# A change to a kernel

A Trainium2 kernel in raw Bass. Each change is traced through the code before it is run; then its result is given, and at the end why.

## The inputs

The reference program's inputs, by name, type and shape:

~~~text
L0_attn_a_x: float32 [2, 512, 256]
L0_attn_a_block_values: float32 [128, 64, 64, 16]
L0_attn_a_cols: int32 [128]
L0_attn_a_rows: int32 [128]
L0_attn_b_Wq: float32 [2048, 256]
L0_attn_b_Wk: float32 [512, 256]
L0_attn_b_Wv: float32 [512, 256]
L0_attn_b_Wo: float32 [256, 2048]
L0_attn_b_q_scale: float32 [128]
L0_attn_b_k_scale: float32 [128]
L0_ffn_gate_w: float32 [16, 256]
L0_ffn_w13: float32 [16, 352, 256]
L0_ffn_w2: float32 [16, 256, 176]
L0_ffn_sw13: float32 [704, 256]
L0_ffn_sw2: float32 [256, 352]
~~~

## The kernel

This version passes the check below. Parts that the changes do not touch are left out, as marked.

~~~python
from contextlib import ExitStack
import concourse.bass as bass
from concourse import mybir
F32 = mybir.dt.float32
F32R = mybir.dt.float32r
BF16 = mybir.dt.bfloat16
I32 = mybir.dt.int32
ALU = mybir.AluOpType
ACT = mybir.ActivationFunctionType
AX_X = mybir.AxisListType.X
P = 128
B, C, D = 2, 512, 256
NT = B * C // P
GC = C // P
KH = D // P
NBLK, BS, KS = 128, 64, 16
NCB = C // BS
NST = KS // 2
HO = BS // 2
XPITCH = 272
NE, EI, TOPK = 16, 176, 6
NRT = NE * EI // P
SI = 2 * EI
SHARED = (SI - 2 * P, P, P)
NSH = len(SHARED)
NTILE = NSH + NRT
HALF = B * C // 2
HT = NT // 2
NH, NKV, HD = 16, 4, 128
REP = NH // NKV
NU = B * REP
NQ = C // P
POFF = [P * (j * (j + 1) // 2) for j in range(NQ + 1)]
TOFF = [P * sum(NQ - i for i in range(k)) for k in range(NQ + 1)]
FIRST_W2 = KH * 2 * SHARED[0]
LN_EPS = 1e-5
QK_EPS = 1e-6
MASKED = -1e30
def keep_busy(t, pm, bank, count):
    for _ in range(count):
        t.matmul(bank[:], pm["zeros"][:, 0:P], pm["zeros"][:], start=True, stop=True)
def layernorm_factors(tag, cm, pm):
    stats, moments, var_eps, rstd, X = (pm[n] for n in ("stats", "moments", "var_eps", "rstd", "X"))
    s = {n: cm(f"{tag}_{n}") for n in ("stats_done", "moments_done", "var_ready", "rstd_ready")}
    def statistics(v, tiles):
        for t in tiles:
            v.bn_stats(stats[:, t, :], X[:, t, :]).then_inc(s["stats_done"], 1)
    def variances(v, half, count):
        part = slice(half * HT, half * HT + HT)
        v.wait_ge(s["stats_done"], count)
        for t in range(half * HT, half * HT + HT):
            v.bn_aggr(moments[:, t, :], stats[:, t, :]).then_inc(s["moments_done"], 1)
        v.wait_ge(s["moments_done"], half * HT + HT)
        v.tensor_scalar(var_eps[:, part], moments[:, part, 1], LN_EPS, None, ALU.add).then_inc(s["var_ready"], 1)
    def powers(g, half):
        part = slice(half * HT, half * HT + HT)
# ... lines 57 to 59 left out
    return dict(statistics=statistics, variances=variances, powers=powers, rstd_ready=s["rstd_ready"])
def layernorm_engines(tag, factors, early, busy, ctx, nc, cm, pm, ps):
    sb = lambda n, s, d: ctx.enter_context(nc.sbuf_tensor(f"{tag}_{n}", s, d))
# ... lines 63 to 66 left out
    X = pm["X"]
    def vector(v, between=None):
        def normalize(half):
            v.wait_ge(factors["rstd_ready"], half + 1)
            for t in range(half * HT, half * HT + HT):
                v.tensor_scalar(xn[:, t, :], X[:, t, :], moments[:, t, 0:1], rstd[:, t:t + 1],
                                ALU.subtract, ALU.mult).then_inc(s["xn_ready"], 1)
        def low_half(half):
            for kh in range(KH):
# ... lines 76 to 78 left out
                v.tensor_tensor(xt_lo[:, kh, dst], ps[4 + b][:], xt_hi[:, kh, dst].bitcast(F32),
                                ALU.subtract).then_inc(s["xt_lo_done"], 1)
        normalize(0)
        if not early:
# ... lines 83 to 104 left out
            a.activation(xt_hi[:, kh, half * HALF:half * HALF + HALF], ps[4 + b][:], ACT.Copy)\
             .then_inc(s["xt_hi_done"], 1)
    return xt_hi, xt_lo, s["xt_hi_done"], s["xt_lo_done"], dict(vector=vector, tensor=tensor, scalar=scalar)
def conv_phase(nc, cm, pm, ps, ins, wconv, following, prefetch):
    with ExitStack() as ctx:
        sb = lambda n, s, d: ctx.enter_context(nc.sbuf_tensor(f"cv_{n}", s, d))
        x_dup = sb("x_dup", [P, B, NCB, D], F32)
        xc_hi, xc_lo = sb("xc_hi", [P, NCB, B, XPITCH], F32R), sb("xc_lo", [P, NCB, B, XPITCH], F32R)
        raw = [sb(f"raw{i}", [P, HO * P], F32) for i in range(4)]
        ws_hi = [sb(f"ws_hi{i}", [P, NCB * NCB, BS], F32R) for i in range(2)]
        ws_lo = [sb(f"ws_lo{i}", [P, NCB * NCB, BS], F32R) for i in range(2)]
        colrow = sb("colrow", [P, 2], I32)
        colrow_f = sb("colrow_f", [P, 2], F32)
        pair = sb("pair", [P, 1], F32)
        high = sb("high", [P, 1], F32)
        pair_iota, pair_iota_f = sb("pair_iota", [P, NCB * NCB], I32), sb("pair_iota_f", [P, NCB * NCB], F32)
        onehot = sb("onehot", [P, NCB * NCB], F32)
        ones = pm["ones"]
        zeros = pm["zeros"]
        any_high = sb("any_high", [1, 1], I32)
        stats, moments = sb("stats", [P, B * NCB, 6], F32), sb("moments", [P, B * NCB, 2], F32)
        var_eps, rstd = sb("var_eps", [P, B * NCB], F32), sb("rstd", [P, B * NCB], F32)
        s = {n: cm(f"cv_{n}") for n in (
            "x_in", "zeros_ready", "ones_ready", "xd_in", "cr_in", "iota_done", "const_done", "cr_conv", "pair_part", "pair_ready", "onehot_ready",
            "count_ready", "flag_ready", "stats_done", "moments_done", "var_ready", "rstd_ready", "xn_ready",
            "pads_ready", "xc_hi_done", "xc_lo_done", "summed", "ws_hi_done", "ws_lo_done", "ws_free", "conv_done",
            "x_added")}
        raw_in = [cm(f"cv_raw_in{i}") for i in range(4)]
        PARTS = (4, 2, 2, 2)
        first_in = [[cm(f"cv_first_in{i}_{q}") for q in range(n)] for i, n in enumerate(PARTS)]
        X = pm["X"]
        block = ctx.enter_context(nc.Block())
        WARM = 32
        BANKS = 4
        LAST_ORDER = (2, 3, 0, 1)
        OB = HO // BANKS
        @block.sync
        def _(sp):
            sp.dma_start(colrow[:, 0:1], ins["cols"].rearrange("(n a) -> n a", a=1)).then_inc(s["cr_in"], 16)
            sp.dma_start(colrow[:, 1:2], ins["rows"].rearrange("(n a) -> n a", a=1)).then_inc(s["cr_in"], 16)
            for b in range(B):
                for k in range(2):
                    sp.dma_start(x_dup[k * BS:(k + 1) * BS, b, :, :],
                                 ins["x"][b].rearrange("(c i) t -> i c t", i=BS)).then_inc(s["xd_in"], 16)
            for h in range(4):
                n = HO * P // PARTS[h]
                for q in range(PARTS[h]):
                    part = slice(q * n, (q + 1) * n)
                    sp.dma_start(raw[h][:, part], wconv[h][:, part]).then_inc(first_in[h][q], 16)
            with sp.Fori(1, NST // 2) as i:
                for h in range(4):
                    sp.wait_ge(s["summed"], i * 4 * BANKS + (h - 4 + 1) * BANKS)
                    sp.dma_start(raw[h][:], wconv[bass.ds(i * 4 + h, 1)].rearrange("a n f -> (a n) f"))\
                      .then_inc(raw_in[h], 16)
            sp.dma_start(X[:], ins["x"].rearrange("b (g p) t -> p (b g) t", p=P)).then_inc(s["x_in"], 16)
            prefetch[0](sp)
        @block.scalar
        def _(a):
            def round_input(b, k):
                a.wait_ge(s["pads_ready"], 2)
                a.wait_ge(s["xn_ready"], NCB * (b + 1))
                lo = KS - 1 - k
                a.activation(xc_hi[k * BS:(k + 1) * BS, :, b, lo:lo + D], x_dup[k * BS:(k + 1) * BS, b, :, :],
                             ACT.Copy).then_inc(s["xc_hi_done"], 1)
            def round_stage(st, slot, banks=range(2 * BANKS)):
                if 0 in banks:
                    a.wait_ge(s["ws_free"], st + 1)
                for q in banks:
                    a.wait_ge(s["summed"], st * 2 * BANKS + q + 1)
                    h, bk = divmod(q, BANKS)
                    o0 = h * HO + bk * OB
                    a.activation(ws_hi[slot][:, :, o0:o0 + OB].rearrange("p c o -> p o c"),
                                 ps[bk][:].rearrange("p (o c) -> p o c", o=OB), ACT.Copy)\
                     .then_inc(s["ws_hi_done"], 1)
            round_stage(0, 0, range(0, 4))
            round_input(0, 0)
            round_stage(0, 0, range(4, 5))
            round_input(0, 1)
            round_stage(0, 0, range(5, 7))
            round_input(1, 0)
            round_stage(0, 0, range(7, 8))
            round_stage(1, 1, range(0, 1))
            round_input(1, 1)
            round_stage(1, 1, range(1, 8))
            with a.Fori(1, NST // 2) as i:
                for u in range(2):
                    round_stage(i * 2 + u, u)
        def split_input(engine, b, k):
            lo = KS - 1 - k
            engine.wait_ge(s["xc_hi_done"], 2 * b + k + 1)
            engine.tensor_tensor(xc_lo[k * BS:(k + 1) * BS, :, b, lo:lo + D], x_dup[k * BS:(k + 1) * BS, b, :, :],
                                 xc_hi[k * BS:(k + 1) * BS, :, b, lo:lo + D].bitcast(F32),
                                 ALU.subtract).then_inc(s["xc_lo_done"], 1)
        @block.gpsimd
        def _(g):
            g.iota(pair_iota[:], pattern=[[1, NCB * NCB]], base=0, channel_multiplier=0).then_inc(s["iota_done"], 1)
            g.memset(pm["minus_half"][:], -0.5).then_inc(s["const_done"], 1)
            g.memset(pm["ident"][:], 0.0).then_inc(s["const_done"], 1)
            g.memset(pm["ident_b"][:], 0.0).then_inc(s["const_done"], 1)
            g.memset(pm["causal"][:], 0.0).then_inc(s["const_done"], 1)
            for x in (xc_hi, xc_lo):
                g.memset(x[:, :, :, 0:KS - 1].bitcast(F32), 0.0).then_inc(s["pads_ready"], 1)
            g.wait_ge(s["const_done"], 4)
            for m in (pm["ident"], pm["ident_b"]):
                g.affine_select(out=m[:], in_=m[:], compare_op=ALU.not_equal, fill=1.0, base=0,
                                pattern=[[-1, P]], channel_multiplier=1)
            g.affine_select(out=pm["causal"][:], in_=pm["causal"][:], compare_op=ALU.is_ge, fill=MASKED, base=0,
                            pattern=[[-1, P]], channel_multiplier=1)
            for b in range(B):
                part = slice(b * NCB, (b + 1) * NCB)
                g.wait_ge(s["var_ready"], b + 1)
                g.tensor_tensor(rstd[:, part], var_eps[:, part], pm["minus_half"][:, part], ALU.pow)\
                 .then_inc(s["rstd_ready"], 1)
            g.wait_ge(s["rstd_ready"], B)
            for b in range(B):
                split_input(g, b, 1)
            g.wait_ge(s["xc_lo_done"], 2 * B)
            following["powers"](g, 0)
        @block.vector
        def _(v):
            v.memset(zeros[:], 0.0).then_inc(s["zeros_ready"], 1)
            v.memset(ones[:], 1.0).then_inc(s["ones_ready"], 1)
            v.wait_ge(s["cr_in"], 32)
            v.tensor_copy(colrow_f[:], colrow[:]).then_inc(s["cr_conv"], 1)
            v.wait_ge(s["iota_done"], 1)
            v.tensor_copy(pair_iota_f[:], pair_iota[:]).then_inc(s["cr_conv"], 1)
            v.wait_ge(s["cr_conv"], 2)
            v.scalar_tensor_tensor(out=pair[:], in0=colrow_f[:, 0:1], scalar=float(NCB), in1=colrow_f[:, 1:2],
                                   op0=ALU.mult, op1=ALU.add).then_inc(s["pair_part"], 1)
            v.tensor_tensor(high[:], colrow_f[:, 0:1], colrow_f[:, 1:2], ALU.max).then_inc(s["pair_part"], 1)
            v.wait_ge(s["pair_part"], 2)
            v.tensor_scalar(onehot[:], pair_iota_f[:], pair[:, 0:1], None, ALU.is_equal).then_inc(s["onehot_ready"], 1)
            v.tensor_scalar(high[:], high[:], float(NCB // 2), None, ALU.is_ge).then_inc(s["pair_ready"], 1)
            v.wait_ge(s["count_ready"], 1)
            v.tensor_scalar(any_high[:], ps[0][0:1, 0:1], 0.5, None, ALU.is_ge).then_inc(s["flag_ready"], 1)
            def low_stage(st, slot, banks=range(2 * BANKS)):
                for q in banks:
                    v.wait_ge(s["ws_hi_done"], st * 2 * BANKS + q + 1)
                    h, bk = divmod(q, BANKS)
                    o0 = h * HO + bk * OB
                    v.tensor_tensor(ws_lo[slot][:, :, o0:o0 + OB].rearrange("p c o -> p o c"),
                                    ps[bk][:].rearrange("p (o c) -> p o c", o=OB),
                                    ws_hi[slot][:, :, o0:o0 + OB].bitcast(F32).rearrange("p c o -> p o c"),
                                    ALU.subtract).then_inc(s["ws_lo_done"], 1)
            v.wait_ge(s["xd_in"], 64)
            for b in range(B):
                tiles = range(b * NCB, (b + 1) * NCB)
                for n in tiles:
                    v.bn_stats(stats[:, n, :], x_dup[:, b, n % NCB, :]).then_inc(s["stats_done"], 1)
                for n in tiles:
                    v.wait_ge(s["stats_done"], n + 1)
                    v.bn_aggr(moments[:, n, :], stats[:, n, :]).then_inc(s["moments_done"], 1)
                v.wait_ge(s["moments_done"], (b + 1) * NCB)
                part = slice(b * NCB, (b + 1) * NCB)
                v.tensor_scalar(var_eps[:, part], moments[:, part, 1], LN_EPS, None, ALU.add)\
                 .then_inc(s["var_ready"], 1)
            low_stage(0, 0, range(3))
            for b in range(B):
                v.wait_ge(s["rstd_ready"], b + 1)
                for c in range(NCB):
                    n = b * NCB + c
                    v.tensor_scalar(x_dup[:, b, c, :], x_dup[:, b, c, :], moments[:, n, 0:1], rstd[:, n:n + 1],
                                    ALU.subtract, ALU.mult).then_inc(s["xn_ready"], 1)
                low_stage(0, 0, range(3 + b, 4 + b))
            low_stage(0, 0, range(5, 6))
            split_input(v, 0, 0)
            low_stage(0, 0, range(6, 8))
            split_input(v, 1, 0)
            low_stage(1, 1)
            with v.Fori(1, NST // 2) as i:
                for u in range(2):
                    low_stage(i * 2 + u, u)
            v.wait_ge(s["x_in"], 16)
            for n, r in enumerate(LAST_ORDER):
                v.wait_ge(s["conv_done"], n + 1)
                dst = X[:].rearrange("p (b g) t -> p g b t", b=B)[:, r]
                v.tensor_tensor(dst, dst, ps[4 + r][:].rearrange("p (b t) -> p b t", b=B), ALU.add)\
# ... lines 282 to 287 left out
        def _(t):
            t.wait_ge(s["zeros_ready"], 1)
            def open_accumulators(steps):
                for n in steps:
                    t.matmul(ps[4 + n % GC][:], zeros[:, 0:P], zeros[:], start=n < GC, stop=False)
            open_accumulators(range(2 * GC))
            t.wait_ge(s["pair_ready"], 1)
            t.wait_ge(s["ones_ready"], 1)
            t.matmul(ps[0][0:1, 0:1], high[:, 0:1], ones[:, 0:1], start=True, stop=True).then_inc(s["count_ready"], 1)
            open_accumulators(range(2 * GC, WARM))
            t.sem_inc(s["ws_free"], 2)
            def sum_blocks(st, slot, use, first):
                for h in range(2):
                    if use is not None:
                        t.wait_ge(raw_in[2 * slot + h], 16 * use)
                    for bk in range(BANKS):
                        if use is None:
                            t.wait_ge(first_in[2 * slot + h][bk * PARTS[2 * slot + h] // BANKS], 16)
                        if not (first and h == 0):
                            t.wait_ge(s["ws_lo_done"], st * 2 * BANKS + (h - 1) * BANKS + bk + 1)
                        for o in range(OB):
                            w0 = (bk * OB + o) * P
                            m = t.matmul(ps[bk][:, o * NCB * NCB:(o + 1) * NCB * NCB],
                                         raw[2 * slot + h][:, w0:w0 + P], onehot[:], start=True, stop=True)
                        m.then_inc(s["summed"], 1)
            def products(slot, c, r, tap):
                w = c * NCB + 2 * r
                hi, lo = (x[:, c, :, bass.ds(tap, D)] for x in (xc_hi, xc_lo))
                w_hi, w_lo = (x[slot][:, w:w + 2, :].rearrange("p c o -> p (c o)") for x in (ws_hi, ws_lo))
                for lhs, rhs in ((w_hi, hi), (w_lo, hi), (w_hi, lo)):
                    t.matmul(ps[4 + r][:], lhs, rhs, start=False, stop=False)
            def convolve(st, slot, last=False):
                t.wait_ge(s["ws_lo_done"], (st + 1) * 2 * BANKS)
                with t.If(flag != 0):
                    for c in range(NCB):
                        for r in range(GC):
                            if c >= NCB // 2 or r >= GC // 2:
                                products(slot, c, r, st * 2)
                if not last:
                    for c in range(NCB // 2):
                        for r in range(GC // 2):
                            products(slot, c, r, st * 2)
                else:
                    for r in LAST_ORDER:
                        if r < GC // 2:
                            for c in range(NCB // 2):
                                products(slot, c, r, st * 2)
                        t.matmul(ps[4 + r][:], zeros[:, 0:P], zeros[:], start=False,
                                 stop=True).then_inc(s["conv_done"], 1)
            t.wait_ge(s["onehot_ready"], 1)
            t.wait_ge(s["flag_ready"], 1)
            sum_blocks(0, 0, None, True)
            sum_blocks(1, 1, None, False)
            flag = t.value_load(any_high[0:1, 0:1], min_val=0, max_val=1)
            t.wait_ge(s["xc_lo_done"], 2 * B)
            with t.Fori(0, NST // 2 - 1) as i:
                for u in range(2):
                    convolve(i * 2 + u, u)
                    t.sem_inc(s["ws_free"], 1)
                    sum_blocks(i * 2 + u + 2, u, i + 1, False)
            for u in range(2):
                convolve(NST - 2 + u, u, last=u == 1)
            keep_busy(t, pm, ps[1], 8)
def ffn_phase(nc, cm, pm, ps, ins, tag, factors, early, prefetched, following, prefetch, out):
    with ExitStack() as ctx:
        sb = lambda n, s, d: ctx.enter_context(nc.sbuf_tensor(f"{tag}_{n}", s, d))
        xt_hi, xt_lo, xt_hi_done, xt_done, ln = layernorm_engines(tag, factors, early, (8, 4), ctx, nc, cm, pm, ps)
        WC = KH * 2 * P
# ... lines 356 to 367 left out
        NEP = NE + 2
# ... lines 369 to 377 left out
        LOGITS_T, LOGITS, TOKEN_WEIGHTS = 0, 2, 3
        LOGITS_COPIED, EXPONENTS = 0, 3
        SHIFTED = 2
        w_in = [cm(f"{tag}_w_in{i}") for i in range(2)]
        X = pm["X"]
        pg, pu, py = ps[0:4:2], ps[1:4:2], ps[4:8]
        block = ctx.enter_context(nc.Block())
        @block.sync
        def _(sp):
            def load(m, slot, w13, w2, rows):
                sp.dma_start(wraw[slot][:, 0:KH * 2 * rows], w13).then_inc(w_in[slot], 16)
                sp.dma_start(wraw[slot][0:rows, WC:WC + D], w2).then_inc(w_in[slot], 16)
            r0 = SHARED[0]
            for m in range(1, NSH):
                rows = SHARED[m]
                load(m, m % 2, ins[f"sw13_{m}"], ins["sw2"][r0:r0 + rows, :], rows)
                r0 += rows
            if prefetch is not None:
                sp.wait_ge(s["w2_lo_done"], 1)
                prefetch[0](sp)
            with sp.Fori(0, NRT // 2) as i:
                for u in range(2):
                    sp.wait_ge(s["w2_lo_done"], i * 2 + (NSH + u - 1))
                    load(None, (NSH + u) % 2, ins["w13"][bass.ds(i * 2 + u, 1)].rearrange("a p f -> (a p) f"),
                         ins["w2"][bass.ds(i * 2 + u, 1)].rearrange("a p f -> (a p) f"), P)
            if out is not None:
                for q in range(4):
                    sp.wait_ge(s["x_added"], q + 1)
                    b, g0 = divmod(2 * q, GC)
                    sp.dma_start(out[b].rearrange("(g p) t -> p g t", p=P)[:, g0:g0 + 2, :],
                                 X[:, 2 * q:2 * q + 2, :]).then_inc(s["out_done"], 16)
                sp.wait_ge(s["out_done"], 64)
# ... lines 410 to 413 left out
        def columns(part):
            return (slice(0, HALF), 0) if part is None else (slice(part * HALF // 2, (part + 1) * HALF // 2), part)
# ... lines 416 to 537 left out
            def spread(x, n=NE):
                return x[:].unsqueeze(2).to_broadcast([P, NT, n])
# ... lines 540 to 715 left out
def attention_phase(nc, cm, pm, ps, ins, factors, prefetched, following, prefetch):
    with ExitStack() as ctx:
        sb = lambda n, s, d: ctx.enter_context(nc.sbuf_tensor(f"at_{n}", s, d))
        xt_hi, xt_lo, _, xt_done, ln = layernorm_engines("at", factors, False, (8, 9), ctx, nc, cm, pm, ps)
        GW = (REP + 2) * HD
# ... lines 721 to 746 left out
        X = pm["X"]
# ... lines 748 to 750 left out
        S_BANK = ((0, 0), (0, P), (1, 0), (2, 0))
        QSUM_COL = 3 * P
        Q_BANK, T_BANK, O_BANK = 3, 4, 7
        Y_BANKS = {False: (4, 5, 6, 7), True: (3, 0, 6, 7)}
        KV_BANK = (3, 0, 1, 2)
        T_CUTS = (0, TOFF[1], TOFF[2], TOFF[4])
        block = ctx.enter_context(nc.Block())
        def steps_of(k):
            return (k if k < NU else None, k - 1 if 1 <= k <= NU else None, k - 2 if 2 <= k <= NU else None,
                    k + 1 if k + 1 < NU else None)
        @block.sync
        def _(sp):
            sp.dma_start(raw_q, ins["wqkv"][0].rearrange("p (k f) -> p k f", k=KH)[:, :, 0:REP * HD])\
              .then_inc(s["w_in"], 16)
            sp.dma_start(scales[:, 0:1], ins["q_scale"].rearrange("(d a) -> d a", a=1)).then_inc(s["scale_in"], 16)
            sp.dma_start(scales[:, 1:2], ins["k_scale"].rearrange("(d a) -> d a", a=1)).then_inc(s["scale_in"], 16)
            sp.dma_start(oraw[:], ins["wo"][0]).then_inc(s["o_in"], 16)
            sp.wait_ge(s["wkv_lo_done"], 1)
            prefetch[0](sp)
            with sp.Fori(1, NKV) as g:
                sp.wait_ge(s["wq_lo_done"], g)
                sp.dma_start(wraw[:], ins["wqkv"][bass.ds(g, 1)].rearrange("a p f -> (a p) f")).then_inc(s["w_in"], 16)
                sp.wait_ge(s["wo_lo_done"], g)
                sp.dma_start(oraw[:], ins["wo"][bass.ds(g, 1)].rearrange("a p f -> (a p) f")).then_inc(s["o_in"], 16)
# ... lines 775 to 869 left out
        def _(p):
            def low_kv_weights(g):
                p.wait_ge(s["wkv_hi_done"], g + 1)
                p.tensor_tensor(wkv_lo[:], first_kv if isinstance(g, int) else raw_kv, wkv_hi[:].bitcast(F32), ALU.subtract).then_inc(s["wkv_lo_done"], 1)
            def low_q_weights(g):
                p.wait_ge(s["wq_hi_done"], g + 1)
                p.tensor_tensor(wq_lo[:], raw_q, wq_hi[:].bitcast(F32), ALU.subtract).then_inc(s["wq_lo_done"], 1)
            low_kv_weights(0)
            factors["powers"](p, 1)
            low_q_weights(0)
            def key_factors(g):
                for b in range(B):
                    part = slice(b * NQ, (b + 1) * NQ)
                    p.wait_ge(s["ksum_eps_done"], g * B + (b + 1))
                    p.tensor_tensor(krs[:, part], ksum_eps[:, part], pm["minus_half"][:, part], ALU.pow)\
                     .then_inc(s["krs_done"], 1)
            def query_factor(g, u):
                p.wait_ge(s["qsum_done"], g * NU + (u + 1))
                p.tensor_tensor(qrs[:, u % 2, :], qsum[:, u % 2, :], pm["minus_half"][:, 0:NQ], ALU.pow)\
                 .then_inc(s["qrs_done"], 1)
            def group(g, last):
                for u in range(1, NU):
                    query_factor(g, u)
                    if u == 2:
                        p.wait_ge(s["wo_hi_done"], g + 1)
                        p.tensor_tensor(wo_lo[:].rearrange("p h d -> p (h d)"), oraw[:],
                                        wo_hi[:].rearrange("p h d -> p (h d)").bitcast(F32), ALU.subtract)\
                         .then_inc(s["wo_lo_done"], 1)
                    if u == 4 and not last:
                        low_kv_weights(g + 1)
                if not last:
                    low_q_weights(g + 1)
                    key_factors(g + 1)
                    query_factor(g + 1, 0)
            key_factors(0)
            query_factor(0, 0)
            with p.Fori(0, NKV - 1) as g:
                group(g, False)
            group(NKV - 1, True)
            following["powers"](p, 0)
# ... lines 910 to 1223 left out
def build(nc, ins, out):
    with ExitStack() as ctx:
        cm = lambda n: ctx.enter_context(nc.semaphore(n))
        sb = lambda n, s, d: ctx.enter_context(nc.sbuf_tensor(n, s, d))
        ps = [ctx.enter_context(nc.psum_tensor(f"bank{i}", [P, 512], F32)) for i in range(8)]
        pm = {
            "X": sb("X", [P, NT, D], F32),
            "ident": sb("ident", [P, P], F32),
            "ident_b": sb("ident_b", [P, P], BF16),
            "causal": sb("causal", [P, P], BF16),
            "zeros": sb("zeros", [P, B * D], BF16),
# ... lines 1235 to 1243 left out
        factors = [layernorm_factors(tag, cm, pm) for tag in ("f1", "at", "f2")]
        first_in = cm("first_in")
        def first_ffn(sp, with_gate):
            if with_gate:
                sp.dma_start(pm["gate_w"][:], ins["gate_w"]).then_inc(first_in, 16)
            rows = SHARED[0]
            sp.dma_start(pm["first_w"][:, 0:KH * 2 * rows], ins["sw13_0"]).then_inc(first_in, 16)
            sp.dma_start(pm["first_w"][0:rows, FIRST_W2:FIRST_W2 + D], ins["sw2"][0:rows, :]).then_inc(first_in, 16)
        def first_attention(sp):
            sp.dma_start(pm["first_w"][:, 0:KH * 2 * HD].rearrange("p (k f) -> p k f", k=KH),
                         ins["wqkv"][0].rearrange("p (k f) -> p k f", k=KH)[:, :, REP * HD:(REP + 2) * HD])\
              .then_inc(first_in, 16)
        prefetch = [(lambda sp: first_ffn(sp, True), lambda e: e.wait_ge(first_in, 48)),
                    (first_attention, lambda e: e.wait_ge(first_in, 64)),
                    (lambda sp: first_ffn(sp, False), lambda e: e.wait_ge(first_in, 96))]
        conv_phase(nc, cm, pm, ps, ins, ins["wconv"], factors[0], prefetch[0])
        ffn_phase(nc, cm, pm, ps, ins, "f1", factors[0], True, prefetch[0], factors[1], prefetch[1], None)
        attention_phase(nc, cm, pm, ps, ins, factors[1], prefetch[1], factors[2], prefetch[2])
        ffn_phase(nc, cm, pm, ps, ins, "f2", factors[2], False, prefetch[2], None, None, out)
def kernel(**inputs):
# ... lines 1264 to 1269 left out
    layouts = {
        "x": a["attn_a_x"],
        "cols": a["attn_a_cols"],
        "rows": a["attn_a_rows"],
        "wconv": a["attn_a_block_values"].reshape(NBLK, 2, HO, BS, NST, 2).transpose(4, 1, 0, 2, 5, 3)
                 .reshape(2 * NST, NBLK, HO * P),
        "gate_w": a["ffn_gate_w"].reshape(NE, KH, P).transpose(2, 1, 0).reshape(P, KH * NE),
        "w13": routed13.transpose(1, 2, 0, 3, 4).reshape(2, NRT, P, KH, P).transpose(1, 4, 3, 0, 2)
               .reshape(NRT, P, KH * 2 * P),
# ... lines 1279 to 1288 left out
    for m, rows in enumerate(SHARED):
# ... lines 1290 to 1292 left out
    arrays, ins = {}, {}
    for name, value in layouts.items():
        value = np.ascontiguousarray(value)
        arrays[f"in_{name}"] = value
        ins[name] = nc.dram_tensor(f"in_{name}", value.shape, mybir.dt.from_np(value.dtype), kind="ExternalInput").ap()
    out = nc.dram_tensor("out", (B, C, D), F32, kind="ExternalOutput").ap()
# ... lines 1299 to 1301 left out
~~~

## The check

Each version is built for the chip and then run in the instruction-level simulator with its race detector on. The run must end, and the outputs must be finite and agree with the reference within bounds. A version can fail by a data race, a semaphore race, a deadlock, NaN or inf, wrong values, a read of memory that it has not written, or a refusal by the build. The simulator fills memory that was never written with NaN and refuses most reads of bytes that still belong to an earlier tile.

## Change 1, to the kernel above

~~~diff
--- before.py
+++ after.py
@@ -16,8 +16,9 @@
 NBLK, BS, KS = 128, 64, 16
 NCB = C // BS
 NST = KS // 2
-HO = BS // 2
 XPITCH = 272
+NPE, ND = 5, 3
+CO, OB, DB = 16, 8, 8
 NE, EI, TOPK = 16, 176, 6
 NRT = NE * EI // P
 SI = 2 * EI
@@ -105,57 +106,99 @@
             a.activation(xt_hi[:, kh, half * HALF:half * HALF + HALF], ps[4 + b][:], ACT.Copy)\
              .then_inc(s["xt_hi_done"], 1)
     return xt_hi, xt_lo, s["xt_hi_done"], s["xt_lo_done"], dict(vector=vector, tensor=tensor, scalar=scalar)
-def conv_phase(nc, cm, pm, ps, ins, wconv, following, prefetch):
+def conv_phase(nc, cm, pm, ps, ins, following, prefetch):
     with ExitStack() as ctx:
         sb = lambda n, s, d: ctx.enter_context(nc.sbuf_tensor(f"cv_{n}", s, d))
-        x_dup = sb("x_dup", [P, B, NCB, D], F32)
+        NW = NCB * NCB
+        CHUNK = CO * P
+        DROW = ND * BS
+        NDC = NBLK // DB
+        shared = sb("shared", [P, 3 * DB * DROW], F32)
+        x_dup = shared[:, 0:B * NCB * D].rearrange("p (b c t) -> p b c t", b=B, c=NCB)
+        raw_d = [shared[:, i * DB * DROW:(i + 1) * DB * DROW].rearrange("p (n f) -> p n f", n=DB) for i in range(3)]
         xc_hi, xc_lo = sb("xc_hi", [P, NCB, B, XPITCH], F32R), sb("xc_lo", [P, NCB, B, XPITCH], F32R)
-        raw = [sb(f"raw{i}", [P, HO * P], F32) for i in range(4)]
-        ws_hi = [sb(f"ws_hi{i}", [P, NCB * NCB, BS], F32R) for i in range(2)]
-        ws_lo = [sb(f"ws_lo{i}", [P, NCB * NCB, BS], F32R) for i in range(2)]
+        raw = [sb(f"raw{i}", [P, CHUNK], F32) for i in range(3)]
+        ws_hi = [sb(f"ws_hi{i}", [P, NW, BS], F32R) for i in range(2)]
+        ws_lo = [sb(f"ws_lo{i}", [P, NW, BS], F32R) for i in range(2)]
+        acc = sb("acc", [P, NW, DROW], F32)
         colrow = sb("colrow", [P, 2], I32)
         colrow_f = sb("colrow_f", [P, 2], F32)
+        line = sb("line", [1, 2, NBLK], I32)
+        line_f = sb("line_f", [1, 2, NBLK], F32)
+        line_pair = sb("line_pair", [1, NBLK], I32)
         pair = sb("pair", [P, 1], F32)
         high = sb("high", [P, 1], F32)
-        pair_iota, pair_iota_f = sb("pair_iota", [P, NCB * NCB], I32), sb("pair_iota_f", [P, NCB * NCB], F32)
-        onehot = sb("onehot", [P, NCB * NCB], F32)
+        pair_iota, pair_iota_f = sb("pair_iota", [P, NW], I32), sb("pair_iota_f", [P, NW], F32)
+        onehot = sb("onehot", [P, NW], F32)
         ones = pm["ones"]
         zeros = pm["zeros"]
         any_high = sb("any_high", [1, 1], I32)
         stats, moments = sb("stats", [P, B * NCB, 6], F32), sb("moments", [P, B * NCB, 2], F32)
         var_eps, rstd = sb("var_eps", [P, B * NCB], F32), sb("rstd", [P, B * NCB], F32)
         s = {n: cm(f"cv_{n}") for n in (
-            "x_in", "zeros_ready", "ones_ready", "xd_in", "cr_in", "iota_done", "const_done", "cr_conv", "pair_part", "pair_ready", "onehot_ready",
+            "x_in", "zeros_ready", "ones_ready", "cr_in", "line_in", "iota_done", "const_done",
+            "cr_conv", "pair_part", "pair_ready", "onehot_ready", "acc_zeroed", "added",
             "count_ready", "flag_ready", "stats_done", "moments_done", "var_ready", "rstd_ready", "xn_ready",
-            "pads_ready", "xc_hi_done", "xc_lo_done", "summed", "ws_hi_done", "ws_lo_done", "ws_free", "conv_done",
+            "pads_ready", "xc_hi_done", "xc_lo_v", "xc_lo_g", "summed", "ws_hi_done", "ws_lo_done", "ws_free", "conv_done",
             "x_added")}
-        raw_in = [cm(f"cv_raw_in{i}") for i in range(4)]
-        PARTS = (4, 2, 2, 2)
-        first_in = [[cm(f"cv_first_in{i}_{q}") for q in range(n)] for i, n in enumerate(PARTS)]
+        xd_in = [cm(f"cv_xd_in{b}") for b in range(B)]
+        raw_in = [cm(f"cv_raw_in{i}") for i in range(3)]
+        raw_d_in = [cm(f"cv_raw_d_in{i}") for i in range(3)]
+        first_in = [cm(f"cv_first_in{q}") for q in range(CO // OB)]
         X = pm["X"]
         block = ctx.enter_context(nc.Block())
-        WARM = 32
+        WARM = 22
         BANKS = 4
+        SB = BS // OB
+        CB = CO // OB
         LAST_ORDER = (2, 3, 0, 1)
-        OB = HO // BANKS
+        PIECES = 4
+        PW = NW // PIECES
+        def splits_before(st):
+            return st * SB if st < NPE else NPE * SB + (st - NPE) * PIECES
         @block.sync
         def _(sp):
+            def blocks_first(c):
+                if c >= 3:
+                    sp.wait_ge(s["summed"], (c - 2) * CB)
+                sp.dma_start(raw[c % 3][:], ins["wconv"][c]).then_inc(raw_in[c % 3], 16)
+            def taps_first(d):
+                if d >= 3:
+                    sp.wait_ge(s["added"], 2 + 2 * DB * (d - 2))
+                else:
+                    sp.wait_ge(s["xc_lo_v"], 1 if d == 0 else B)
+                    sp.wait_ge(s["xc_lo_g"], 1 if d == 0 else B)
+                sp.dma_start(raw_d[d % 3], ins["wtaps"][d].rearrange("p (n f) -> p n f", n=DB)).then_inc(raw_d_in[d % 3], 16)
+            def input_copies(b):
+                for k in range(2):
+                    sp.dma_start(x_dup[k * BS:(k + 1) * BS, b, :, :],
+                                 ins["x"][b].rearrange("(c i) t -> i c t", i=BS)).then_inc(xd_in[b], 16)
             sp.dma_start(colrow[:, 0:1], ins["cols"].rearrange("(n a) -> n a", a=1)).then_inc(s["cr_in"], 16)
             sp.dma_start(colrow[:, 1:2], ins["rows"].rearrange("(n a) -> n a", a=1)).then_inc(s["cr_in"], 16)
-            for b in range(B):
-                for k in range(2):
-                    sp.dma_start(x_dup[k * BS:(k + 1) * BS, b, :, :],
-                                 ins["x"][b].rearrange("(c i) t -> i c t", i=BS)).then_inc(s["xd_in"], 16)
-            for h in range(4):
-                n = HO * P // PARTS[h]
-                for q in range(PARTS[h]):
-                    part = slice(q * n, (q + 1) * n)
-                    sp.dma_start(raw[h][:, part], wconv[h][:, part]).then_inc(first_in[h][q], 16)
-            with sp.Fori(1, NST // 2) as i:
-                for h in range(4):
-                    sp.wait_ge(s["summed"], i * 4 * BANKS + (h - 4 + 1) * BANKS)
-                    sp.dma_start(raw[h][:], wconv[bass.ds(i * 4 + h, 1)].rearrange("a n f -> (a n) f"))\
-                      .then_inc(raw_in[h], 16)
+            for q in range(CB):
+                part = slice(q * CHUNK // CB, (q + 1) * CHUNK // CB)
+                sp.dma_start(raw[0][:, part], ins["wconv"][0][:, part]).then_inc(first_in[q], 16)
+            blocks_first(1)
+            sp.dma_start(line[:, 0, :], ins["cols"].rearrange("(a n) -> a n", a=1)).then_inc(s["line_in"], 16)
+            sp.dma_start(line[:, 1, :], ins["rows"].rearrange("(a n) -> a n", a=1)).then_inc(s["line_in"], 16)
+            input_copies(0)
+            blocks_first(2)
+            blocks_first(3)
+            input_copies(1)
+            for c in range(4, 8):
+                blocks_first(c)
+            taps_first(0)
+            blocks_first(8)
+            taps_first(1)
+            taps_first(2)
+            blocks_first(9)
+            blocks_first(10)
+            taps_first(3)
+            for c, tail in ((11, (4,)), (12, (5,)), (13, (6,)), (14, (7, 8)), (15, (9,)), (16, (10,)), (17, (11,)),
+                            (18, (12, 13, 14)), (19, (15,))):
+                blocks_first(c)
+                for d in tail:
+                    taps_first(d)
             sp.dma_start(X[:], ins["x"].rearrange("b (g p) t -> p (b g) t", p=P)).then_inc(s["x_in"], 16)
             prefetch[0](sp)
         @block.scalar
@@ -166,38 +209,45 @@
                 lo = KS - 1 - k
                 a.activation(xc_hi[k * BS:(k + 1) * BS, :, b, lo:lo + D], x_dup[k * BS:(k + 1) * BS, b, :, :],
                              ACT.Copy).then_inc(s["xc_hi_done"], 1)
-            def round_stage(st, slot, banks=range(2 * BANKS)):
+            def round_banks(st, banks=range(SB)):
+                slot = st % 2
                 if 0 in banks:
                     a.wait_ge(s["ws_free"], st + 1)
                 for q in banks:
-                    a.wait_ge(s["summed"], st * 2 * BANKS + q + 1)
-                    h, bk = divmod(q, BANKS)
-                    o0 = h * HO + bk * OB
-                    a.activation(ws_hi[slot][:, :, o0:o0 + OB].rearrange("p c o -> p o c"),
-                                 ps[bk][:].rearrange("p (o c) -> p o c", o=OB), ACT.Copy)\
+                    a.wait_ge(s["summed"], st * SB + q + 1)
+                    a.activation(ws_hi[slot][:, :, q * OB:(q + 1) * OB],
+                                 ps[q % BANKS][:].rearrange("p (w o) -> p w o", o=OB), ACT.Copy)\
                      .then_inc(s["ws_hi_done"], 1)
-            round_stage(0, 0, range(0, 4))
+            def round_sums(st):
+                slot, e = st % 2, st - NPE
+                a.wait_ge(s["ws_free"], st + 1)
+                a.wait_ge(s["added"], 2 + 2 * NBLK)
+                for q in range(PIECES):
+                    a.activation(ws_hi[slot][:, q * PW:(q + 1) * PW, :],
+                                 acc[:, q * PW:(q + 1) * PW, e * BS:(e + 1) * BS], ACT.Copy).then_inc(s["ws_hi_done"], 1)
+            round_banks(0, range(0, 8))
+            round_banks(1, range(0, 1))
             round_input(0, 0)
-            round_stage(0, 0, range(4, 5))
+            round_banks(1, range(1, 2))
             round_input(0, 1)
-            round_stage(0, 0, range(5, 7))
+            round_banks(1, range(2, 4))
             round_input(1, 0)
-            round_stage(0, 0, range(7, 8))
-            round_stage(1, 1, range(0, 1))
+            round_banks(1, range(4, 5))
             round_input(1, 1)
-            round_stage(1, 1, range(1, 8))
-            with a.Fori(1, NST // 2) as i:
-                for u in range(2):
-                    round_stage(i * 2 + u, u)
-        def split_input(engine, b, k):
+            round_banks(1, range(5, 8))
+            for st in range(2, NPE):
+                round_banks(st)
+            for st in range(NPE, NST):
+                round_sums(st)
+        def split_input(engine, b, k, done):
             lo = KS - 1 - k
             engine.wait_ge(s["xc_hi_done"], 2 * b + k + 1)
             engine.tensor_tensor(xc_lo[k * BS:(k + 1) * BS, :, b, lo:lo + D], x_dup[k * BS:(k + 1) * BS, b, :, :],
                                  xc_hi[k * BS:(k + 1) * BS, :, b, lo:lo + D].bitcast(F32),
-                                 ALU.subtract).then_inc(s["xc_lo_done"], 1)
+                                 ALU.subtract).then_inc(done, 1)
         @block.gpsimd
         def _(g):
-            g.iota(pair_iota[:], pattern=[[1, NCB * NCB]], base=0, channel_multiplier=0).then_inc(s["iota_done"], 1)
+            g.iota(pair_iota[:], pattern=[[1, NW]], base=0, channel_multiplier=0).then_inc(s["iota_done"], 1)
             g.memset(pm["minus_half"][:], -0.5).then_inc(s["const_done"], 1)
             g.memset(pm["ident"][:], 0.0).then_inc(s["const_done"], 1)
             g.memset(pm["ident_b"][:], 0.0).then_inc(s["const_done"], 1)
@@ -212,13 +262,15 @@
                             pattern=[[-1, P]], channel_multiplier=1)
             for b in range(B):
                 part = slice(b * NCB, (b + 1) * NCB)
+                g.memset(acc[:, b * NW // 2:(b + 1) * NW // 2, :], 0.0).then_inc(s["acc_zeroed"], 1)
                 g.wait_ge(s["var_ready"], b + 1)
                 g.tensor_tensor(rstd[:, part], var_eps[:, part], pm["minus_half"][:, part], ALU.pow)\
                  .then_inc(s["rstd_ready"], 1)
             g.wait_ge(s["rstd_ready"], B)
             for b in range(B):
-                split_input(g, b, 1)
-            g.wait_ge(s["xc_lo_done"], 2 * B)
+                split_input(g, b, 1, s["xc_lo_g"])
+            g.wait_ge(s["xc_lo_v"], B)
+            g.wait_ge(s["xc_lo_g"], B)
             following["powers"](g, 0)
         @block.vector
         def _(v):
@@ -237,43 +289,87 @@
             v.tensor_scalar(high[:], high[:], float(NCB // 2), None, ALU.is_ge).then_inc(s["pair_ready"], 1)
             v.wait_ge(s["count_ready"], 1)
             v.tensor_scalar(any_high[:], ps[0][0:1, 0:1], 0.5, None, ALU.is_ge).then_inc(s["flag_ready"], 1)
-            def low_stage(st, slot, banks=range(2 * BANKS)):
+            def low_banks(st, banks=range(SB)):
+                slot = st % 2
                 for q in banks:
-                    v.wait_ge(s["ws_hi_done"], st * 2 * BANKS + q + 1)
-                    h, bk = divmod(q, BANKS)
-                    o0 = h * HO + bk * OB
-                    v.tensor_tensor(ws_lo[slot][:, :, o0:o0 + OB].rearrange("p c o -> p o c"),
-                                    ps[bk][:].rearrange("p (o c) -> p o c", o=OB),
-                                    ws_hi[slot][:, :, o0:o0 + OB].bitcast(F32).rearrange("p c o -> p o c"),
+                    v.wait_ge(s["ws_hi_done"], st * SB + q + 1)
+                    v.tensor_tensor(ws_lo[slot][:, :, q * OB:(q + 1) * OB],
+                                    ps[q % BANKS][:].rearrange("p (w o) -> p w o", o=OB),
+                                    ws_hi[slot][:, :, q * OB:(q + 1) * OB].bitcast(F32),
                                     ALU.subtract).then_inc(s["ws_lo_done"], 1)
-            v.wait_ge(s["xd_in"], 64)
-            for b in range(B):
-                tiles = range(b * NCB, (b + 1) * NCB)
-                for n in tiles:
+            def low_sums(st):
+                slot, e = st % 2, st - NPE
+                for q in range(PIECES):
+                    v.wait_ge(s["ws_hi_done"], splits_before(st) + q + 1)
+                    v.tensor_tensor(ws_lo[slot][:, q * PW:(q + 1) * PW, :],
+                                    acc[:, q * PW:(q + 1) * PW, e * BS:(e + 1) * BS],
+                                    ws_hi[slot][:, q * PW:(q + 1) * PW, :].bitcast(F32),
+                                    ALU.subtract).then_inc(s["ws_lo_done"], 1)
+            def add_blocks(d):
+                _, pairs = nc.values_load_multi_w_load_instructions(
+                    line_pair[0:1, d * DB:(d + 1) * DB], engines=[mybir.EngineType.DVE], min_val=0, max_val=NW - 1,
+                    skip_runtime_bounds_check_because="columns and rows are numbers of channel blocks, 0 to 7 each")
+                v.wait_ge(raw_d_in[d % 3], 16 * (d // 3 + 1))
+                for n in range(DB):
+                    for k in range(2):
+                        v.wait_ge(s["added"], (d * DB + n) * 2 + k + 1)
+                        part = slice(k * DROW // 2, (k + 1) * DROW // 2)
+                        dst = acc[:, bass.ds(pairs[n], 1), part].rearrange("p a f -> p (a f)")
+                        v.tensor_tensor(dst, dst, raw_d[d % 3][:, n, part], ALU.add).then_inc(s["added"], 1)
+            def statistics(b):
+                v.wait_ge(xd_in[b], 32)
+                for n in range(b * NCB, (b + 1) * NCB):
                     v.bn_stats(stats[:, n, :], x_dup[:, b, n % NCB, :]).then_inc(s["stats_done"], 1)
-                for n in tiles:
+            def variances(b):
+                for n in range(b * NCB, (b + 1) * NCB):
                     v.wait_ge(s["stats_done"], n + 1)
                     v.bn_aggr(moments[:, n, :], stats[:, n, :]).then_inc(s["moments_done"], 1)
                 v.wait_ge(s["moments_done"], (b + 1) * NCB)
                 part = slice(b * NCB, (b + 1) * NCB)
                 v.tensor_scalar(var_eps[:, part], moments[:, part, 1], LN_EPS, None, ALU.add)\
                  .then_inc(s["var_ready"], 1)
-            low_stage(0, 0, range(3))
-            for b in range(B):
+            def normalize(b):
                 v.wait_ge(s["rstd_ready"], b + 1)
                 for c in range(NCB):
                     n = b * NCB + c
                     v.tensor_scalar(x_dup[:, b, c, :], x_dup[:, b, c, :], moments[:, n, 0:1], rstd[:, n:n + 1],
                                     ALU.subtract, ALU.mult).then_inc(s["xn_ready"], 1)
-                low_stage(0, 0, range(3 + b, 4 + b))
-            low_stage(0, 0, range(5, 6))
-            split_input(v, 0, 0)
-            low_stage(0, 0, range(6, 8))
-            split_input(v, 1, 0)
-            low_stage(1, 1)
-            with v.Fori(1, NST // 2) as i:
-                for u in range(2):
-                    low_stage(i * 2 + u, u)
+            low_banks(0, range(0, 2))
+            statistics(0)
+            variances(0)
+            low_banks(0, range(2, 4))
+            v.wait_ge(s["line_in"], 32)
+            v.tensor_copy(line_f[:], line[:]).then_inc(s["cr_conv"], 1)
+            v.wait_ge(s["cr_conv"], 3)
+            v.scalar_tensor_tensor(out=line_pair[:], in0=line_f[:, 0, :], scalar=float(NCB), in1=line_f[:, 1, :],
+                                   op0=ALU.mult, op1=ALU.add).then_inc(s["cr_conv"], 1)
+            low_banks(0, range(4, 6))
+            normalize(0)
+            low_banks(0, range(6, 7))
+            statistics(1)
+            variances(1)
+            low_banks(0, range(7, 8))
+            low_banks(1, range(0, 1))
+            normalize(1)
+            low_banks(1, range(1, 2))
+            split_input(v, 0, 0, s["xc_lo_v"])
+            low_banks(1, range(2, 5))
+            split_input(v, 1, 0, s["xc_lo_v"])
+            low_banks(1, range(5, 8))
+            v.sem_inc(s["added"], 2)
+            v.wait_ge(s["cr_conv"], 4)
+            v.wait_ge(s["acc_zeroed"], 2)
+            d = 0
+            for st in range(2, NPE):
+                for _ in range(2 if st == 2 else 1):
+                    add_blocks(d)
+                    d += 1
+                for q in range(0, SB, 2):
+                    low_banks(st, range(q, q + 2))
+                    add_blocks(d)
+                    d += 1
+            for st in range(NPE, NST):
+                low_sums(st)
             v.wait_ge(s["x_in"], 16)
             for n, r in enumerate(LAST_ORDER):
                 v.wait_ge(s["conv_done"], n + 1)
@@ -296,57 +392,63 @@
             t.matmul(ps[0][0:1, 0:1], high[:, 0:1], ones[:, 0:1], start=True, stop=True).then_inc(s["count_ready"], 1)
             open_accumulators(range(2 * GC, WARM))
             t.sem_inc(s["ws_free"], 2)
-            def sum_blocks(st, slot, use, first):
-                for h in range(2):
-                    if use is not None:
-                        t.wait_ge(raw_in[2 * slot + h], 16 * use)
-                    for bk in range(BANKS):
-                        if use is None:
-                            t.wait_ge(first_in[2 * slot + h][bk * PARTS[2 * slot + h] // BANKS], 16)
-                        if not (first and h == 0):
-                            t.wait_ge(s["ws_lo_done"], st * 2 * BANKS + (h - 1) * BANKS + bk + 1)
-                        for o in range(OB):
-                            w0 = (bk * OB + o) * P
-                            m = t.matmul(ps[bk][:, o * NCB * NCB:(o + 1) * NCB * NCB],
-                                         raw[2 * slot + h][:, w0:w0 + P], onehot[:], start=True, stop=True)
-                        m.then_inc(s["summed"], 1)
+            def sum_blocks(st):
+                for q in range(SB):
+                    c, part = st * (BS // CO) + q // CB, q % CB
+                    if c > 0 and part == 0:
+                        t.wait_ge(raw_in[c % 3], 16 * (c // 3 + (c % 3 > 0)))
+                    if st * SB + q >= BANKS:
+                        t.wait_ge(s["ws_lo_done"], st * SB + q - BANKS + 1)
+                    if c == 0:
+                        t.wait_ge(first_in[part], 16)
+                    for o in range(OB):
+                        w0 = (part * OB + o) * P
+                        m = t.matmul(ps[q % BANKS][:].rearrange("p (w o) -> p w o", o=OB)[:, :, o],
+                                     raw[c % 3][:, w0:w0 + P], onehot[:], start=True, stop=True)
+                    m.then_inc(s["summed"], 1)
             def products(slot, c, r, tap):
                 w = c * NCB + 2 * r
                 hi, lo = (x[:, c, :, bass.ds(tap, D)] for x in (xc_hi, xc_lo))
                 w_hi, w_lo = (x[slot][:, w:w + 2, :].rearrange("p c o -> p (c o)") for x in (ws_hi, ws_lo))
                 for lhs, rhs in ((w_hi, hi), (w_lo, hi), (w_hi, lo)):
                     t.matmul(ps[4 + r][:], lhs, rhs, start=False, stop=False)
-            def convolve(st, slot, last=False):
-                t.wait_ge(s["ws_lo_done"], (st + 1) * 2 * BANKS)
+            def high_products(st):
                 with t.If(flag != 0):
                     for c in range(NCB):
                         for r in range(GC):
                             if c >= NCB // 2 or r >= GC // 2:
-                                products(slot, c, r, st * 2)
-                if not last:
-                    for c in range(NCB // 2):
-                        for r in range(GC // 2):
-                            products(slot, c, r, st * 2)
-                else:
-                    for r in LAST_ORDER:
-                        if r < GC // 2:
-                            for c in range(NCB // 2):
-                                products(slot, c, r, st * 2)
-                        t.matmul(ps[4 + r][:], zeros[:, 0:P], zeros[:], start=False,
-                                 stop=True).then_inc(s["conv_done"], 1)
+                                products(st % 2, c, r, st * 2)
+            def convolve(st):
+                t.wait_ge(s["ws_lo_done"], splits_before(st + 1) if st < NPE else splits_before(st) + PIECES // 2)
+                for c in range(NCB // 2):
+                    for r in range(GC // 2):
+                        products(st % 2, c, r, st * 2)
+                t.wait_ge(s["ws_lo_done"], splits_before(st + 1))
+                high_products(st)
+                t.matmul(ps[4][:, 0:1], zeros[:, 0:P], zeros[:, 0:1], start=False, stop=False)\
+                 .then_inc(s["ws_free"], 1)
+            def convolve_last(st):
+                t.wait_ge(s["ws_lo_done"], splits_before(st + 1))
+                high_products(st)
+                for r in LAST_ORDER:
+                    if r < GC // 2:
+                        for c in range(NCB // 2):
+                            products(st % 2, c, r, st * 2)
+                    t.matmul(ps[4 + r][:], zeros[:, 0:P], zeros[:], start=False,
+                             stop=True).then_inc(s["conv_done"], 1)
             t.wait_ge(s["onehot_ready"], 1)
             t.wait_ge(s["flag_ready"], 1)
-            sum_blocks(0, 0, None, True)
-            sum_blocks(1, 1, None, False)
+            sum_blocks(0)
+            sum_blocks(1)
             flag = t.value_load(any_high[0:1, 0:1], min_val=0, max_val=1)
-            t.wait_ge(s["xc_lo_done"], 2 * B)
-            with t.Fori(0, NST // 2 - 1) as i:
-                for u in range(2):
-                    convolve(i * 2 + u, u)
-                    t.sem_inc(s["ws_free"], 1)
-                    sum_blocks(i * 2 + u + 2, u, i + 1, False)
-            for u in range(2):
-                convolve(NST - 2 + u, u, last=u == 1)
+            t.wait_ge(s["xc_lo_v"], B)
+            t.wait_ge(s["xc_lo_g"], B)
+            for st in range(NPE - 2):
+                convolve(st)
+                sum_blocks(st + 2)
+            for st in range(NPE - 2, NST - 1):
+                convolve(st)
+            convolve_last(NST - 1)
             keep_busy(t, pm, ps[1], 8)
 def ffn_phase(nc, cm, pm, ps, ins, tag, factors, early, prefetched, following, prefetch, out):
     with ExitStack() as ctx:
@@ -1256,7 +1358,7 @@
         prefetch = [(lambda sp: first_ffn(sp, True), lambda e: e.wait_ge(first_in, 48)),
                     (first_attention, lambda e: e.wait_ge(first_in, 64)),
                     (lambda sp: first_ffn(sp, False), lambda e: e.wait_ge(first_in, 96))]
-        conv_phase(nc, cm, pm, ps, ins, ins["wconv"], factors[0], prefetch[0])
+        conv_phase(nc, cm, pm, ps, ins, factors[0], prefetch[0])
         ffn_phase(nc, cm, pm, ps, ins, "f1", factors[0], True, prefetch[0], factors[1], prefetch[1], None)
         attention_phase(nc, cm, pm, ps, ins, factors[1], prefetch[1], factors[2], prefetch[2])
         ffn_phase(nc, cm, pm, ps, ins, "f2", factors[2], False, prefetch[2], None, None, out)
@@ -1271,8 +1373,10 @@
         "x": a["attn_a_x"],
         "cols": a["attn_a_cols"],
         "rows": a["attn_a_rows"],
-        "wconv": a["attn_a_block_values"].reshape(NBLK, 2, HO, BS, NST, 2).transpose(4, 1, 0, 2, 5, 3)
-                 .reshape(2 * NST, NBLK, HO * P),
+        "wconv": a["attn_a_block_values"].reshape(NBLK, BS // CO, CO, BS, NST, 2)[:, :, :, :, 0:NPE]
+                 .transpose(4, 1, 0, 2, 5, 3).reshape(NPE * (BS // CO), NBLK, CO * P),
+        "wtaps": a["attn_a_block_values"].reshape(NBLK // DB, DB, BS, BS, NST, 2)[:, :, :, :, NPE:]
+                 .transpose(0, 5, 3, 1, 4, 2).reshape(NBLK // DB, P, DB * ND * BS),
         "gate_w": a["ffn_gate_w"].reshape(NE, KH, P).transpose(2, 1, 0).reshape(P, KH * NE),
         "w13": routed13.transpose(1, 2, 0, 3, 4).reshape(2, NRT, P, KH, P).transpose(1, 4, 3, 0, 2)
                .reshape(NRT, P, KH * 2 * P),
~~~

### Trace

1. Hunks in order.
- Constants: `HO` goes; `NPE, ND = 5, 3`, `CO, OB, DB = 16, 8, 8`.
- Buffers: `shared` [128, 4608] holds `x_dup` and `raw_d[0..2]`; three `raw` of 2048 floats; new `acc`, `line`, `line_f`, `line_pair`. `xd_in` splits per batch, `xc_lo_done` into `xc_lo_v` and `xc_lo_g`; new `added`, `acc_zeroed`, `line_in`, `raw_d_in`. Sync issues 20 weight chunks and 16 tap chunks.
- Scalar: `round_banks` (banks `q % 4`), `round_sums` (reads `acc`).
- GpSimd: `NW` in the iota, memsets of `acc`, split semaphores.
- Vector: `low_banks`, `low_sums`, `add_blocks`, new order.
- Tensor: `sum_blocks` with stepped PSUM output, `convolve` with two waits, `ws_free` on a matmul.
- Call site; layouts `wconv` and `wtaps`.

2. Space, bytes per partition. `shared` 18432, `xc_hi` and `xc_lo` 34816, `raw` 24576, `ws` 65536, `acc` 64·192·4 = 49152, `line*` 2560, small tiles about 1400: about 196500. Before: 16384 + 34816 + 65536 + 65536 + 1400, about 183700. The growth is about 12800. The Trainium skill, SBUF — State Buffer, gives about 208 KiB usable, 212992 bytes. The printed `pm` tiles take 8192 + 512 + 256 + 256 + 1024 = 10240, leaving about 6200. Lines 1235 to 1243, which size `first_w`, `gate_w` and others, are left out, so the total cannot be formed. The question stays open.

3. Does a tap load overwrite `x_dup` under a reader? Batch 0 is floats 0..2047, batch 1 is 2048..4095. `raw_d[0]` is 0..1535, `raw_d[1]` 1536..3071, `raw_d[2]` 3072..4607. `taps_first(0)` waits for `xc_lo_v` ≥ 1 and `xc_lo_g` ≥ 1, the two batch 0 splits, each of which waited on its `round_input` through `xc_hi_done`, behind `xn_ready` ≥ 8. Taps 1 and 2 wait for 2 on both. Separate semaphores make each count name one engine, and these waits close the overlap.

4. Weight ring. Chunk c gives two banks, so it is finished at `summed` = 2(c+1). `blocks_first(c)` waits `(c - 2) * CB`: c=3 waits 2 (chunk 0), c=10 waits 16 (chunk 7), c=19 waits 34 (chunk 16). The reader waits `16 * (c // 3 + (c % 3 > 0))`: c=1 gives 16, c=3 gives 16 (chunk 0 used `first_in`), c=4 gives 32, c=19 gives 112, the seventh load of slot 1. One load per slot is in flight at a time. Bank reuse: global bank n waits `ws_lo_done` ≥ n−3, the vector read of bank n−4, which followed the scalar read. The first write to `ps[0]` follows `flag_ready`.

5. Stepped PSUM output. Each matmul writes 64 columns of step 8 with `start=True`; a start clears bits, not data, and nothing accumulates in banks 0..3. All eight o fill 512 columns. Chunk `4st + q // 2`, part `q % 2` gives output channel 8q + o, matching `ws_hi[slot][:, :, q * OB:(q + 1) * OB]`. In `wtaps` the partition is (tap parity, input), the free side (n, stage, output); `acc[..., e * BS:(e + 1) * BS]` picks stage 5+e. Indices agree.

6. Can the queues lock? Sync holds `input_copies(1)` behind `blocks_first(3)` (`summed` ≥ 2, banks 0 and 1 of stage 0, free). Chunks 4..7 need `summed` 4..10. Bank 9 needs `ws_lo_done` ≥ 6, which vector gives before `normalize(0)`. `taps_first(0)` needs `round_input(0, 0)` and `(0, 1)`, reached after stage 1 banks 0 and 1 from chunk 4. Chunk 8 needs `summed` ≥ 12, taps 1 and 2 need `round_input(1, 1)` after bank 12 from chunk 6. Vector runs add0, add1, low(2, 0..1), add2 and so on: 2+4, 1+4, 1+4 = 16 chunks. Tap d waits `2 + 16(d − 2)`, the end of add(d−3). Tap 3 needs add0, which of the tap loads needs only tap 0. Tap 4 follows chunk 11 (`summed` ≥ 18) and needs add1. Tap 8 needs add5, after low(2, 6..7), from chunk 11 already issued. Tap 14 needs add11, which precedes stage 4 lows. Chunk 19 needs `summed` ≥ 34, bank 33, needing `ws_lo_done` ≥ 30 and `convolve(2)`, available from chunks up to 16. Tap 15 needs add12, after low(4, 0..1). No cycle appears.

7. `ws_free`. It starts at 2; the zero matmul after `convolve(st)` lifts it to st+3, and `round_banks(st)` or `round_sums(st)` waits st+1, the end of `convolve(st − 2)`. The Trainium skill, TensorE: Matmul & The Clock Gate, states that matmuls complete in program order, so the increment covers the products. The matmul adds zero to column 0 of `ps[4]`. `convolve(5)` first waits 40 + 2 pieces, w 0..31; the low products use w = 8c + 2r + 1 ≤ 27. The second wait, 44, covers the rest.

8. `acc` chain. `acc_zeroed` ≥ 2 precedes add0; `round_sums` waits 258 = 2 + 16·16. Add i (i = 2·block + k) waits `added` ≥ i+1, which is 2 + (i−1): adds 0..i−2 complete, since vector is a strict queue. Add i−2 has the same half `part`; add i−1 has the other half, floats 0..95 against 96..191. Real bytes are ordered. The row is a register offset, though: if the race detector takes such an operand as all of `acc`, adds i−1 and i would appear unordered. The Trainium skill does not say.

9. The bare increment. `v.sem_inc(s["added"], 2)` is a sequencer instruction carrying no data. Can different increments meet a wait? Add 0 waits ≥ 1 and add 1 waits ≥ 2; only the seed can meet them, as it precedes them on the same sequencer. Sync waits 18 and scalar 258, both reachable only through vector's own ordered sequence. The wait at 1 is jumped over by 0→2, which the ≥ test accepts.

10. `line_pair`. Vector waits `line_in` ≥ 32, then `cr_conv` ≥ 3 before the multiply-add, then `cr_conv` ≥ 4 before the first register load; the four increments are all vector's. Values 8·col + row lie in 0..63, exact as int32. All operands start at partition 0. `values_load_multi_w_load_instructions` and its keyword are new builder calls whose acceptance the printed code cannot show; sixteen calls load 128 values in unrolled code, and register release is likewise unseen. GpSimd memsets touch SBUF only.

11. Weighing. Counts, aliasing, layouts and queue order all close. Open risks, in order of meeting: a build refusal over space (step 2) or registers (step 10), then a reported race on the register-addressed `acc` adds (step 8). None is established by printed lines. The riskiest new access is `v.tensor_tensor(dst, dst, raw_d[d % 3][:, n, part], ALU.add)`, closed by `v.wait_ge(s["added"], (d * DB + n) * 2 + k + 1)` together with the disjoint halves. The forecast is a pass, with moderate confidence.

Verdict before the run: it passes the check (chance of passing: 57 in 100).

### Result

The version passed the check. It also gave the right result on a Trainium2 chip.

## Why change 1 passed

A near version failed with a data race:

~~~text
RaceCondition: Single-core race (core 0)
WRITE(cv_ws_hi1) without proper synchronization with prior op READ(cv_ws_hi1) which is PE instruction #418, but this WRITE is only synchronized with PE instructions through #415.
Prior Instruction I-3593 :  PE Matmult out=[dt.float32@bank4_set:[[512, 128], [1, 512]]] in=[dt.float32r@cv_xc_lo_set+6:[[4352, 128], [272, 2], [1, 256]], dt.float32r@cv_ws_hi1_set:[[4096, 128], [1, 128]]] start_tensor_calc=False stop_tensor_calc=False tile_size=(128, 128) tile_position=(0, 0) 
[cut]
~~~

From that version to this one:

~~~diff
--- before.py
+++ after.py
@@ -426,5 +426,6 @@
                 t.wait_ge(s["ws_lo_done"], splits_before(st + 1))
                 high_products(st)
-                t.sem_inc(s["ws_free"], 1)
+                t.matmul(ps[4][:, 0:1], zeros[:, 0:P], zeros[:, 0:1], start=False, stop=False)\
+                 .then_inc(s["ws_free"], 1)
             def convolve_last(st):
                 t.wait_ge(s["ws_lo_done"], splits_before(st + 1))
~~~

The weak spot is the reuse of a `ws_hi` slot in `round_sums`, which waits only on `ws_free` and `added`. The zero matmul carrying `.then_inc(s["ws_free"], 1)` keeps it right. The Trainium skill, PSUM — Partial Sum Buffer, states the rule: a sequencer-only increment can fire while earlier matmuls are in flight, an increment on the engine instruction fires at completion, and matmuls complete in program order. The message agrees.

The near version used the bare `t.sem_inc(s["ws_free"], 1)`. The read, I-3593, takes `xc_lo` at +6, so the tap `st * 2` is 6: stage 3, slot 1, c = 0, r = 0, the `(w_hi, lo)` product. With the `flag` branch not taken, 22 + 1 + 5·64 + 3·24 = 415 matmuls precede `convolve(3)`, matching #415; #418 is its third product. The writer is cut from the message; it is likely `round_sums(5)`, waiting for `ws_free` ≥ 6.

The original kernel had the same bare increment, but `round_stage` also waited on `summed`, raised by a later matmul of `sum_blocks`. `round_banks` keeps that cover; `round_sums` has none. The near version on a chip: not run.

The trace in hindsight. Step 7 decided it: the increment rides on a matmul and covers the products. It did not note that `round_sums` lacks the `summed` wait, and step 11 ranked the `acc` add as riskiest instead.

Step 4 is false in "The first write to `ps[0]` follows `flag_ready`": the matmul raising `count_ready` writes `ps[0][0:1, 0:1]` earlier; only the first write of `sum_blocks` follows it. Its "One load per slot is in flight at a time" is also too strong: chunk 0 goes into `raw[0]` as two loads that can be in flight together, each on its own `first_in` semaphore, which does no harm. All counts recompute.

Step 2 rested on left-out lines; steps 8 and 10 on unseen detector and builder behaviour. The pass settles them: the space fits, the register loads build, and no race was reported on the `acc` adds.

To carry over. When a new writer reuses a buffer that matmuls read, list its waits and check that one is raised by a matmul at or after the last reader or by a drain behind it, directly or through another engine that waited for it. A bare `sem_inc` on the tensor queue was safe here only while a second wait on a later matmul covered it.
